# A change to a kernel

A Trainium2 kernel in raw Bass. Each change is traced through the code before it is run; then its result is given, and at the end why.

## The inputs

From the reference program:

~~~python
kernel_name = 'mk_macaron_d2_jaxref_r8_7b9735'
~~~

The reference program's inputs, by name, type and shape:

~~~text
L0_attn_x: float32 [1, 2048, 128]
L0_attn_wq: float32 [128, 128]
L0_attn_bq: float32 [128]
L0_attn_wk: float32 [128, 128]
L0_attn_bk: float32 [128]
L0_attn_wv: float32 [128, 128]
L0_attn_bv: float32 [128]
L0_attn_wo: float32 [128, 128]
L0_attn_bo: float32 [128]
L0_attn_qn_w: float32 [8]
L0_attn_kn_w: float32 [8]
L0_ffn_gate_w: float32 [8, 128]
L0_ffn_gate_b: float32 [8]
L0_ffn_w1: float32 [8, 512, 128]
L0_ffn_b1: float32 [8, 512]
L0_ffn_w2: float32 [8, 128, 512]
L0_ffn_b2: float32 [8, 128]
L1_attn_A_log: float32 [64]
L1_attn_D: float32 [128]
L1_attn_C_re: float32 [128, 64]
L1_attn_C_im: float32 [128, 64]
L1_attn_log_dt: float32 [128]
L1_ffn_norm1_w: float32 [128]
L1_ffn_norm2_w: float32 [128]
L1_ffn_Wq: float32 [128, 128]
L1_ffn_Wdkv: float32 [64, 128]
L1_ffn_Wuk: float32 [128, 64]
L1_ffn_Wuv: float32 [128, 64]
L1_ffn_Wo: float32 [128, 128]
L1_ffn_ln_g: float32 [64]
L1_ffn_ln_b: float32 [64]
L1_ffn_gate_w: float32 [4, 128]
L1_ffn_gate_b: float32 [4]
L1_ffn_W1: float32 [4, 512, 128]
L1_ffn_b1: float32 [4, 512]
L1_ffn_W2: float32 [4, 128, 512]
L1_ffn_b2: float32 [4, 128]
~~~

## The kernel

This version passes the check below. Parts that the changes do not touch are left out, as marked.

~~~python
from contextlib import ExitStack
import concourse.bass as bass
from concourse import mybir
F32 = mybir.dt.float32
BF16 = mybir.dt.bfloat16
U32 = mybir.dt.uint32
ALU = mybir.AluOpType
ACT = mybir.ActivationFunctionType
AX = mybir.AxisListType
P = 128
T = 2048
NT = T // P
D = 128
NH = 16
HD = D // NH
# ... lines 16 to 21 stand in the diff
GT = 4
NG = NT // GT
GW = GT * P
SLOT = 64
# ... lines 26 to 30 left out
SLOTS = (NT + NE0 - 1) * P
HALF = HD // 2
STEP = D // 8
EXPERTS = (NE0, NE0, NE1, NE1)
TILES = tuple(NT + n - 1 for n in EXPERTS)
CHUNKS = tuple(-(-n // GT) for n in TILES)
# ... lines 37 to 40 left out
def on_all(ap, offset, n):
    return bass.AP(tensor=ap.tensor, offset=offset, ap=[[0, P], [1, n]])
# ... lines 43 to 48 left out
class Own:
    def __init__(self, sem):
        self.sem, self.n = sem, 0
    def up(self):
        self.n += 1
        return 1
def build(nc, ins, out, upto=6):
    with ExitStack() as ctx:
        pe, dve, act, pool, sp = nc.tensor, nc.vector, nc.scalar, nc.gpsimd, nc.sync
        def sb(name, shape, dt=F32):
            return ctx.enter_context(nc.sbuf_tensor(name, shape, dt))
# ... lines 60 to 66 stand in the diff
        mask_q, mask_k = sb("mask_q", [P, P], BF16), sb("mask_k", [P, P], BF16)
        pairs2 = sb("pairs2", [P, 32])
        numbers = sb("numbers", [P, 2 * NT + NE0 - 1], U32)
        token_number, no_token = numbers[:, 0:NT], numbers[:, NT:2 * NT + NE0 - 1]
# ... lines 71 to 101 stand in the diff
        alog_col, back_col, neg_back = (sb(n, [P, 1]) for n in ("alog_col", "back_col", "neg_back"))
        logdt_all, alog_all = window_mask[:].rearrange("p k w -> p (k w)"), bo[:, 0:NS]
# ... lines 104 to 118 stand in the diff
        stages = [0]
        def chain(instruction):
            instruction.then_inc(dve_step.sem, dve_step.up())
            dve.wait_ge(dve_step.sem, dve_step.n)
        def leave_stage():
            for e in (pe, dve, act, pool):
                e.drain().then_inc(stage_left, 1)
            stages[0] += 1
            for e in (pe, dve, act, pool, sp):
                e.wait_ge(stage_left, 4 * stages[0])
        x_view = ins["L0_attn_x"][0].rearrange("(i p) f -> p i f", p=P)
# ... lines 130 to 139 stand in the diff
                       (qk_w[:, 1, :], on_all(ins["L0_attn_kn_w"], 0, HD)), (wo0[:], ins["L0_attn_wo"]),
# ... lines 141 to 151 stand in the diff
            pool.wait_ge(pool_step.sem, pool_step.n)
        own_pool(pool.memset(ident[:], 0.0))
        own_pool(pool.affine_select(out=ident[:], in_=ident[:], compare_op=ALU.not_equal, fill=1.0, base=0, pattern=[[-1, P]],
                                    channel_multiplier=1))
        pool.tensor_copy(identb[:], ident[:]).then_inc(set_up, 1)
        pool.memset(mask_q[:], 0.0)
        pool.memset(mask_k[:], 0.0)
        pool.iota(numbers[:], pattern=[[P, 2 * NT + NE0 - 1]], base=0, channel_multiplier=1).then_inc(set_up, 1)
        pool.memset(above[:], 1.0)
        pool.memset(ones[:], 1.0).then_inc(set_up, 1)
        own_pool(pool.memset(pairs2[:], 0.0))
        pool.affine_select(out=above[:], in_=above[:], compare_op=ALU.is_ge, fill=0.0, base=-1, pattern=[[1, P]],
                           channel_multiplier=-1).then_inc(set_up, 1)
        pool.affine_select(out=mask_q[:], in_=mask_q[:], compare_op=ALU.is_ge, fill=MASKED, base=0, pattern=[[-1, P]],
                           channel_multiplier=1).then_inc(set_up, 1)
        pool.affine_select(out=mask_k[:], in_=mask_k[:], compare_op=ALU.is_ge, fill=MASKED, base=0, pattern=[[1, P]],
                           channel_multiplier=-1).then_inc(set_up, 1)
        for r in range(2):
            pool.wait_ge(set_up, 6 + r)
            pool.memset(pairs2[64 * r:64 * r + 64, r:r + 1], 1.0).then_inc(set_up, 1)
# ... lines 172 to 182 stand in the diff
            dve.wait_ge(dve_step.sem, dve_step.n)
            for i in group(g):
                dve.bn_aggr(meanvar[:, i, :], stats[:, i, :]).then_inc(dve_step.sem, dve_step.up())
            dve.wait_ge(dve_step.sem, dve_step.n)
            dve.tensor_scalar(rstd[:, rows_of(g)], meanvar[:, rows_of(g), 1], 1.0, EPS_LN, ALU.mult, ALU.add).then_inc(ln_var, 1)
# ... lines 188 to 204 left out
        def x_loaded(g):
            dve.wait_ge(x_in[g], 16)
        def x_kept(g):
# ... lines 208 to 214 left out
        def turn_rows_pe(f, src, ready, before, gate=None, n_exp=0, calls=0):
            def logits(g):
# ... lines 217 to 219 left out
                mm.then_inc(logits_made, 1)
# ... lines 221 to 231 left out
        def turn_rows_act(f, scale_col=None):
            for g in range(NG):
                act.wait_ge(fm_turned, NG * f + g + 1)
                src, dst = psum[:, 6 + g % 2, :], YT[:, cols_of(g)]
                if scale_col is None:
                    act.activation(dst, src, ACT.Copy).then_inc(fm_copied, 1)
                else:
                    act.activation(dst, src, ACT.Identity, scale=scale_col).then_inc(fm_copied, 1)
        def route_dve(c, gate_b, order):
            n_exp, n_tiles = EXPERTS[c], TILES[c]
            NE_T = NT * n_exp
            of_i = lambda v: v.rearrange("p (i e) -> p i e", e=n_exp)
            of_e = lambda v: v.rearrange("p (e i) -> p e i", e=n_exp)
# ... lines 245 to 251 stand in the diff
            chain(dve.tensor_tensor(eq, eq, order[:].unsqueeze(1).broadcast_to([P, NT, n_exp]), ALU.mult))
            chain(dve.tensor_reduce(best2, eq, AX.X, ALU.max))
            dve.tensor_tensor(hot, eq, bcast(best2, n_exp), ALU.is_equal).then_inc(hot_made, 1)
            dve.wait_ge(hot_made, c + 1)
            tot, run = small[:, 0, 0:NE_T], small[:, 1, 0:NE_T]
            count, padded, end, start, before = (small[:, 3, 16 * k:16 * k + n_exp] for k in range(5))
            dve.wait_ge(tot_made, c + 1)
            chain(dve.tensor_copy(of_e(tot), psum[:, 6, 0:NE_T].rearrange("p (i e) -> p e i", e=n_exp)))
            dve.tensor_tensor_scan(run, ones[:, 0:NE_T], tot, 0.0, ALU.mult, ALU.add).then_inc(dve_step.sem, dve_step.up())
            chain(dve.tensor_reduce(count, of_e(tot), AX.X, ALU.add))
            below = small[:, 5, 0:NE_T].rearrange("p (e s) -> p e s", e=n_exp)
            chain(dve.tensor_tensor(below, bcast(count, NT), tile_start[:, 0:NT].unsqueeze(1).broadcast_to([P, n_exp, NT]), ALU.is_gt))
            chain(dve.tensor_reduce(padded, below, AX.X, ALU.add))
            chain(dve.tensor_scalar(padded, padded, float(P), None, ALU.mult))
            chain(dve.tensor_tensor_scan(end, ones[:, 0:n_exp], padded, 0.0, ALU.mult, ALU.add))
            dve.tensor_tensor(start, end, padded, ALU.subtract).then_inc(dve_step.sem, dve_step.up())
            chain(dve.tensor_tensor(before, of_e(run)[:, :, NT - 1], count, ALU.subtract))
            dve.tensor_tensor(start, start, before, ALU.subtract).then_inc(dve_step.sem, dve_step.up())
            chain(dve.tensor_tensor(run, run, tot, ALU.subtract))
            chain(dve.tensor_tensor(of_e(run), of_e(run), bcast(start, NT), ALU.add))
            place = of_i(tot)
            dve.wait_ge(above_made, c + 1)
            chain(dve.tensor_tensor(place, of_i(psum[:, 7, 0:NE_T]), of_e(run).rearrange("p e i -> p i e"), ALU.add))
            chain(dve.tensor_tensor(place, place, hot, ALU.mult))
# ... lines 276 to 285 stand in the diff
                                    end[:, 0:n_exp - 1].unsqueeze(1).broadcast_to([P, n_tiles, n_exp - 1]), ALU.is_ge))
            chain(dve.tensor_reduce(small[:, 4, 32:32 + n_tiles], reached, AX.X, ALU.add))
            dve.tensor_copy(tile_expert[:, 0:n_tiles], small[:, 4, 32:32 + n_tiles]).then_inc(routed, 1)
            dve.wait_ge(routed, c + 1)
        def route_pe(c):
            NE_T = NT * EXPERTS[c]
# ... lines 292 to 323 stand in the diff
            for g in range(NG):
# ... lines 325 to 448 stand in the diff
        w_mean, w_root, w_scaled, w_weighed, w_part, w_copied, w_rows_turned, w_rows = (
            sem(n) for n in ("w_mean", "w_root", "w_scaled", "w_weighed", "w_part", "w_copied", "w_rows_turned", "w_rows"))
        w_bias_in, w_padded, v_shifted, v_padded = (sem(n) for n in ("w_bias_in", "w_padded", "v_shifted", "v_padded"))
# ... lines 452 to 455 left out
        def windowed_attention(n, f, x_ready):
# ... lines 457 to 478 left out
            def project_pool():
# ... lines 480 to 483 left out
                for g in range(NG):
                    rows = heads(raws[g % 2][:, 1, :, :])
# ... lines 486 to 489 left out
            def project_pe():
# ... lines 491 to 504 left out
                def to_slots(g):
                    pe.wait_ge(w_part, 6 * g + 6)
                    pe.wait_ge(w_copied, 6 * g + 6)
                    for k, src in enumerate((split_q, split_k)):
                        src = src.rearrange("p (i h) s -> p i (h s)", i=GT)
                        for i in range(GT):
                            r = 8 * g + GT * k + i
                            half = psum[:, 4 + r % 2, :].bitcast(BF16).rearrange("p (a t) -> p a t", a=8)
# ... lines 513 to 525 left out
            def project_act():
# ... lines 527 to 534 left out
                for k in range(NG + 4):
# ... lines 536 to 551 left out
                    if 0 <= k - 4:
                        for r in range(8 * (k - 4), 8 * (k - 4) + 8):
                            base = (k - 4) * GW + (r % GT) * P
                            dst = keys[:, :, W + base:W + base + P] if r % 8 >= GT else queries[:, :, base:base + P]
# ... lines 556 to 558 left out
            def project_dve():
# ... lines 560 to 570 left out
                def head_normed(g):
# ... lines 572 to 576 left out
                    rows = heads(raws[g % 2][:, 0, :, :])
                    chain(dve.tensor_tensor(rows, rows, qk_w[:, 0, :].unsqueeze(1).broadcast_to([P, GT * NH, HD]), ALU.mult))
                def split(g):
                    dve.wait_ge(w_padded, 1)
                    for k, (dst, parts) in enumerate(((split_q, Q_PARTS), (split_k, K_PARTS))):
                        src = heads(raws[g % 2][:, k, :, :])
# ... lines 583 to 586 left out
                        for m in range(3):
                            dve.tensor_copy(part_of(dst, parts[m][0]), src).then_inc(w_part, 1)
                            dve.wait_ge(w_part, 6 * g + 3 * k + m + 1)
                            if m < 2:
                                chain(dve.tensor_tensor(rest, src, part_of(dst, parts[m][0]), ALU.subtract))
                                src = rest
# ... lines 593 to 742 left out
            def project_out_dve():
                dve.wait_ge(f_x, 1)
                for g in range(NG):
                    dve.wait_ge(f_projected, g + 1)
                    dst = X[:, rows_of(g), :]
                    dve.tensor_tensor(dst, psum[:, 4 + g % 2, :].rearrange("p (i d) -> p i d", i=GT), dst, ALU.add).then_inc(f_added, 1)
# ... lines 749 to 751 left out
            pool.tensor_tensor(X[:, :, :], X[:, :, :], bo[:].unsqueeze(1).broadcast_to([P, NT, D]), ALU.add).then_inc(f_x, 1)
# ... lines 753 to 762 left out
            sem(n) for n in ("l_padded", "l_rotated", "l_part", "l_copied", "l_keys_turned", "l_keys_act", "l_keys_dve"))
        q_projected, q_raw, q_split = sem("q_projected"), sem("q_raw"), sem("q_split")
# ... lines 765 to 770 stand in the diff
        ORDER = [(0, 0), (0, 1)] + [(g, hq) for g in (1, 2, 3) for hq in range(4)] + [(0, 2), (0, 3)]
        UNITS, LEAD, N_PROB = len(ORDER), 9, 6
# ... lines 773 to 802 left out
        def latent_prepare(B, n, x_ready):
# ... lines 804 to 815 left out
            def prepare_pe():
                def turn_rows(g):
                    if g >= 2:
                        pe.wait_ge(q_raw, 2 * GT * B + g - 1)
                    for k, i in enumerate(group(g)):
                        pe.wait_ge(l_rows, NT * B + i + 1)
                        mm = pe.transpose(psum[:, 6 + g % 2, k * P:(k + 1) * P], ACC[:, i, :], ident[:])
                    mm.then_inc(l_turned, 1)
# ... lines 824 to 855 left out
                def turn_keys(g):
                    pe.wait_ge(l_part, 12 * B + 3 * g + 3)
                    pe.wait_ge(l_copied, 12 * B + 3 * g + 3)
                    rows = split_k.rearrange("p (i h) s -> p i (h s)", i=GT)
                    for i in range(GT):
# ... lines 861 to 864 left out
                        half = psum[:, i, :].bitcast(BF16).rearrange("p (a t) -> p a t", a=8)
# ... lines 866 to 882 left out
            def prepare_act():
# ... lines 884 to 904 left out
                for k in range(NG + 10):
# ... lines 906 to 911 left out
                    if 0 <= k - 6 < NG:
                        act.wait_ge(l_lat_turned, NG * B + k - 5)
                        act.activation(lat_t[:, cols_of(k - 6)], psum[0:KV, 4 + k % 2, :], ACT.Identity, bias=ln_gb[:, 1:2],
                                       scale=ln_gb[:, 0:1]).then_inc(l_lat_t, 1)
# ... lines 916 to 1060 left out
        def latent_attention(B, far):
# ... lines 1062 to 1195 left out
            def attention_act():
# ... lines 1197 to 1200 left out
                for event in events:
# ... lines 1202 to 1212 left out
                    elif kind in ("plain", "shift"):
                        if kind == "plain" and x >= 2:
                            act.wait_ge(a_max_put, dve_base + number["max", (x - 2, 4 * TILES_OF[x - 2] - 1)] + 1)
                        dst = (plain_q if kind == "plain" else shift_q)[x % 2]
# ... lines 1217 to 1237 left out
            def attention_dve():
                dve.wait_ge(l_lat_t, NG * B + NG)
                dve.memset(psum[:, O_BANK, :], 0.0).then_inc(a_cleared, 1)
                for event in events:
# ... lines 1242 to 1255 left out
                    elif kind == "out":
# ... lines 1257 to 1259 left out
                        dst = ACC[:, rows_of(g), 4 * hq * HD:(4 * hq + 4) * HD].rearrange("p i (h d) -> p i h d", h=4)
                        dve.tensor_tensor(dst, back_[:, :, :, 0:HD], bcast(inv_sum, HD), ALU.mult).then_inc(a_max_got, 1)
                        dve.wait_ge(a_max_got, dve_base + number[event] + 1)
                    elif kind == "project":
                        dst = Y[:, rows_of(x), :]
                        dve.tensor_tensor(dst, bank.rearrange("p (i d) -> p i d", i=GT), dst, ALU.add).then_inc(a_max_got, 1)
            def attention_pool():
                def chain_shift(v):
                    g, hq = ORDER[v]
                    heads = split_of(g).rearrange("p (i h) s -> p i h s", i=GT)[:, :, 4 * hq:4 * hq + 4, :]
                    src, rem = (t.rearrange("p (i h) -> p i h", i=GT) for t in (shift, part_))
                    pool.wait_ge(a_least, units + v + 1)
                    for k in range(2):
                        own_pool(pool.tensor_copy(heads[:, :, :, 48 + k], src))
                        own_pool(pool.tensor_tensor(rem, src, heads[:, :, :, 48 + k], ALU.subtract))
                        src = rem
# ... lines 1276 to 1283 left out
                def times_c(q):
# ... lines 1285 to 1287 left out
                    pool.tensor_tensor(E_far[:, s, :], E_far[:, s, :], bcast(c_pair[:, s], P + 1), ALU.mult).then_inc(far_scaled, 1)
                    pool.wait_ge(far_scaled, q + 1)
                tiles_after = {2: (2, (0, 1)), 3: (2, (2, 3)), 6: (3, (0, 1)), 7: (3, (2, 3))}
                if far:
                    pool.wait_ge(pair_made, 2)
                    pool.memset(zero, 0.0)
                    pool.tensor_scalar(logdt_pair[:], logdt_pair[:], alog_col[:, 0:1], -1.0, ALU.mult, ALU.mult).then_inc(rates_made, 1)
                    pool.wait_ge(rates_made, 1)
                for v in range(UNITS):
# ... lines 1297 to 1300 left out
                            next_query(g, i)
                    if far and v in (8, 10):
                        times_c(v - 8)
# ... lines 1304 to 1309 stand in the diff
                for q in range(4):
                    sp.dma_start(bass.AP(tensor=taps.tensor, offset=2 * q * 2 * P, ap=[[2 * P, 2], [8 * 2 * P, 16], [1, P]]),
                                 take(92 * K, T)[32 * q:32 * q + 2, :].rearrange("p (s x) -> p s x", s=16)).then_inc(taps_out, 16)
                sp.dma_start(taps[:, P:2 * P], zero).then_inc(taps_out, 16)
                sp.wait_ge(taps_out, 80)
# ... lines 1315 to 1321 left out
        def latent_block(B, n, c, f, x_ready, far):
# ... lines 1323 to 1325 left out
            dve.tensor_scalar(rstd[:, :], rstd[:, :], 1.0 / D, EPS_RMS, ALU.mult, ALU.add).then_inc(o_mean, 1)
            act.wait_ge(o_mean, B + 1)
            act.activation(rstd[:, :], rstd[:, :], ACT.Sqrt).then_inc(o_root, 1)
            dve.wait_ge(o_root, B + 1)
# ... lines 1330 to 1342 stand in the diff
                    dve.scalar_tensor_tensor(out=X[:, rows_of(g), :], in0=Y[:, rows_of(g), :], scalar=0.5, in1=X[:, rows_of(g), :],
                                             op0=ALU.mult, op1=ALU.add).then_inc(dve_step.sem, dve_step.up())
                    dve.wait_ge(dve_step.sem, dve_step.n)
                if far and s == 7:
                    dve.tensor_scalar(neg_back[:], back_col[:], -1.0, None, ALU.mult).then_inc(neg_made, 1)
                    dve.wait_ge(rates_made, 3)
                    dve.wait_ge(taps_out, 80)
                if far and 0 <= s - 9 < D // STEP:
                    m = STEP * (s - 9)
                    dve.tensor_tensor(b_in[:, m:m + STEP, :], bcast(logdt_all[:, m:m + STEP], NS),
                                      alog_all.unsqueeze(1).broadcast_to([P, STEP, NS]), ALU.mult).then_inc(near_made, 1)
            def toep_in_of(m):
                return toep[:, m:m + STEP, :], bass.AP(tensor=taps.tensor, offset=m * 2 * P, ap=[[1, P], [2 * P, STEP], [1, P]])
            def beside_act(s):
                if far and s == 0:
                    act.wait_ge(taps_out, 80)
                    for m in range(STEP, D, 2 * STEP):
                        dst, src = toep_in_of(m)
                        act.dma_start(dst, src).then_inc(toep_in, 16)
# ... lines 1362 to 1366 left out
                if far and 0 <= s - 9 < D // STEP:
                    part = b_in[:, STEP * (s - 9):STEP * (s - 8), :]
# ... lines 1369 to 1375 stand in the diff
                    dst, src = toep_in_of(m)
                    sp.dma_start(dst, src).then_inc(toep_in, 16)
# ... lines 1378 to 1382 left out
        def state_space(n, x_ready):
            state_in, states, mult = (take(k * K, 64 * C17) for k in (96, 101, 106))
            v3 = lambda t: t.rearrange("p (a c) -> p a c", a=64)
            ysb = [ACC[:, 4 * i:4 * i + 4, :] for i in range(4)]
            layer_norm(n, x_ready)
            def ssm_pool():
# ... lines 1389 to 1396 stand in the diff
                    pe.wait_ge(r_rows, k + 1)
                    if k >= 2:
                        pe.wait_ge(r_added, k - 1)
                    for qd in range(4):
                        mm = pe.transpose(psum[:, 4 + k % 2, qd * P:(qd + 1) * P], ysb[k % 4][:, qd, :], ident[:])
# ... lines 1402 to 1431 left out
            def ssm_dve():
# ... lines 1433 to 1440 left out
                for k in range(8):
                    dve.wait_ge(r_turned, k + 1)
                    dst = X[:, :, 16 * k:16 * k + 16]
# ... lines 1444 to 1479 left out
def kernel(**inputs):
# ... lines 1481 to 1489 left out
    for k, (w1, b1, w2, ne) in enumerate((("L0_ffn_w1", "L0_ffn_b1", "L0_ffn_w2", NE0), ("L1_ffn_W1", "L1_ffn_b1", "L1_ffn_W2", NE1))):
# ... lines 1491 to 1502 left out
    lay("order0", np.tile(np.arange(NE0, 0, -1, dtype=f), (P, 1)))
# ... lines 1504 to 1506 left out
    first = ok & ((np.arange(P)[:, None] >= W) | (col >= W))
    lay("window_mask", np.stack([np.where(first, 0, MASKED), np.where(ok, 0, MASKED)], axis=1).astype(f))
    half = HD // 2
# ... lines 1510 to 1514 left out
    lay("tile_start", np.tile(P * np.arange(NT + NE0 - 1, dtype=f), (P, 1)))
# ... lines 1516 to 1519 left out
    ins = {n: nc.dram_tensor(f"in_{n}", v.shape, mybir.dt.from_np(v.dtype), kind="ExternalInput").ap() for n, v in a.items()}
# ... lines 1521 to 1525 left out
~~~

## The check

Each version is built for the chip and then run in the instruction-level simulator with its race detector on. The run must end, and the outputs must be finite and agree with the reference within bounds. A version can fail by a data race, a semaphore race, a deadlock, NaN or inf, wrong values, a read of memory that it has not written, or a refusal by the build. The simulator fills memory that was never written with NaN and refuses most reads of bytes that still belong to an earlier tile.

## Change 1, to the kernel above

~~~diff
--- before.py
+++ after.py
@@ -16,6 +16,7 @@
 W = 32
 HID = 512
 HC = HID // P
+HB = HID + HC
 NE0, NE1 = 8, 4
 KV = 64
 NS = 64
@@ -60,7 +61,9 @@
         def sem(name):
             return ctx.enter_context(nc.semaphore(name))
         psum = ctx.enter_context(nc.psum_tensor("psum", [P, 8, GW], F32))
-        X, Y, ACC = (sb(n, [P, NT, D]) for n in ("X", "Y", "ACC"))
+        X, Yn, ACCn = sb("X", [P, NT, D]), sb("Yn", [P, NT, D + 1]), sb("ACCn", [P, NT, D + 1])
+        Y, ACC = Yn[:, :, 0:D], ACCn[:, :, 0:D]
+        number_in = lambda rows: rows[:, :, D:D + 1].bitcast(U32)
         YT = sb("YT", [P, T])
         ident, identb = sb("ident", [P, P]), sb("identb", [P, P], BF16)
         ones, above = sb("ones", [P, P]), sb("above", [P, P])
@@ -71,31 +74,29 @@
         stats, meanvar, rstd = sb("stats", [P, NT, 6]), sb("meanvar", [P, NT, 2]), sb("rstd", [P, NT])
         small = sb("small", [P, 8, P])
         big_w = sb("big_w", [P, 64 * 129])
-        w1_0 = big_w[:, 0:NE0 * HID].rearrange("p (e h) -> p e h", e=NE0)
-        w2_0 = big_w[:, NE0 * HID:2 * NE0 * HID].rearrange("p (e c d) -> p e c d", e=NE0, c=HC)
+        w1_0 = big_w[:, 0:NE0 * HB].rearrange("p (e h) -> p e h", e=NE0)
+        w2_0 = big_w[:, NE0 * HB:NE0 * (HB + HID)].rearrange("p (e c d) -> p e c d", e=NE0, c=HC)
         E_far = big_w[:, :].rearrange("p (a x) -> p a x", a=64)
-        w4 = sb("w4", [P, 2 * NE1 * HID])
-        w1_1 = w4[:, 0:NE1 * HID].rearrange("p (e h) -> p e h", e=NE1)
-        w2_1 = w4[:, NE1 * HID:2 * NE1 * HID].rearrange("p (e c d) -> p e c d", e=NE1, c=HC)
+        w4 = sb("w4", [P, NE1 * (HB + HID)])
+        w1_1 = w4[:, 0:NE1 * HB].rearrange("p (e h) -> p e h", e=NE1)
+        w2_1 = w4[:, NE1 * HB:NE1 * (HB + HID)].rearrange("p (e c d) -> p e c d", e=NE1, c=HC)
         arena = sb("arena", [P, 112 * K])
         def take(start, n, dt=F32):
             part = arena[:, start:start + n]
             return part if dt is F32 else part.bitcast(dt)
         hidden_flat = take(96 * K, 4096)
-        sorted_rows = nc.dram_tensor("sorted_rows", (SLOTS, D), F32).ap()
+        sorted_rows = [nc.dram_tensor(f"sorted_rows{c}", (SLOTS, D + 1), F32).ap() for c in range(4)]
         made_rows = nc.dram_tensor("made_rows", (T + SLOTS, D), F32).ap()
-        slot_row = nc.dram_tensor("slot_row", (SLOTS, 1), U32).ap()
         taps = nc.dram_tensor("taps", (D, 2 * P), F32).ap()
-        numbers_view = slot_row.rearrange("(p s) o -> p (s o)", p=P)
-        number_place = sb("number_place", [P, 2, NT], U32)
-        row_of_slot = sb("row_of_slot", [P, NT + NE0 - 1], U32)
         slot = sb("slot", [P, NT], U32)
         tile_expert = sb("tile_expert", [P, NT + NE0 - 1], mybir.dt.int32)
         gate0, gateb0, order0 = (sb(n, [P, NE0]) for n in ("gate0", "gateb0", "order0"))
         gate1, gateb1, order1 = (sb(n, [P, NE1]) for n in ("gate1", "gateb1", "order1"))
+        b1_0, b1_1 = sb("b1_0", [P, NE0 * HC]), sb("b1_1", [P, NE1 * HC])
         tile_start = sb("tile_start", [P, NT + NE0 - 1])
         wqkv, wqd, wukv = sb("wqkv", [P, 3 * D]), sb("wqd", [P, D + KV]), sb("wukv", [KV, 2 * D])
-        wo0, wo1, bo, skip_d = (sb(n, [P, D]) for n in ("wo0", "wo1", "bo", "skip_d"))
+        wo0, wo1, bo = (sb(n, [P, D]) for n in ("wo0", "wo1", "bo"))
+        skip_d = wqkv[:, 0:D]
         qk_w, norm_w, ln_gb = sb("qk_w", [P, 2, HD]), sb("norm_w", [P, 2]), sb("ln_gb", [KV, 2])
         window_mask, rope = sb("window_mask", [P, 2, 2 * W]), sb("rope", [P, 2, NT, HD])
         c_pair, logdt_pair, decay = (sb(n, [P, 64]) for n in ("c_pair", "logdt_pair", "decay"))
@@ -104,15 +105,16 @@
         toep = take(0, D * P).rearrange("p (m x) -> p m x", m=D)
         b_in = take(64 * K, D * NS).rearrange("p (m n) -> p m n", m=D)
         x_in = [sem(f"x_in{g}") for g in range(NG)]
-        const_in, moe0_in, blanked, set_up, stage_left = (sem(n) for n in ("const_in", "moe0_in", "blanked", "set_up", "stage_left"))
+        const_in, gate_in, moe0_in, set_up, stage_left = (sem(n) for n in ("const_in", "gate_in", "moe0_in", "set_up", "stage_left"))
+        blanked = [sem(f"blanked{c}") for c in range(4)]
         dve_step, pool_step = Own(sem("dve_step")), Own(sem("pool_step"))
         ln_var, ln_root, ln_normed = sem("ln_var"), sem("ln_root"), sem("ln_normed")
         fm_turned, fm_copied, logits_made = sem("fm_turned"), sem("fm_copied"), sem("logits_made")
         hot_made, tot_made, above_made, slots_made, routed = (sem(n) for n in ("hot_made", "tot_made", "above_made", "slots_made", "routed"))
-        no_token_out, rows_out, numbers_out, numbers_back = (sem(n) for n in ("no_token_out", "rows_out", "numbers_out", "numbers_back"))
+        rows_out, w1_set = sem("rows_out"), sem("w1_set")
         tile_in = [sem(f"tile_in{q}") for q in range(max(CHUNKS))]
-        x_turned, x_copied, layer1_made, pre_made = (sem(n) for n in ("x_turned", "x_copied", "layer1_made", "pre_made"))
-        hid_turned, hid_made, layer2_made, row_made = (sem(n) for n in ("hid_turned", "hid_made", "layer2_made", "row_made"))
+        x_turned, x_copied, layer1_made, layer2_made = (sem(n) for n in ("x_turned", "x_copied", "layer1_made", "layer2_made"))
+        hid_act, hid_dve, row_made = (sem(n) for n in ("hid_act", "hid_dve", "row_made"))
         rows_made = [sem(f"rows_made{k}") for k in range(2)]
         made_in = [sem(f"made_in{g}") for g in range(NG)]
         bias0_in, bias1_in = sem("bias0_in"), sem("bias1_in")
@@ -130,10 +132,16 @@
         out_view = out[0].rearrange("(i p) f -> p i f", p=P)
         for g in range(NG):
             sp.dma_start(X[:, rows_of(g), :], x_view[:, rows_of(g), :]).then_inc(x_in[g], 16)
-        moe0_loads = ((gate0[:], ins["gate0"]), (gateb0[:], on_all(ins["L0_ffn_gate_b"], 0, NE0)), (tile_start[:], ins["tile_start"]),
-                      (order0[:], ins["order0"]), (w1_0, ins["w1_0"]), (w2_0, ins["w2_0"]))
+        gate_loads = ((gate0[:], ins["gate0"]), (gateb0[:], on_all(ins["L0_ffn_gate_b"], 0, NE0)), (tile_start[:], ins["tile_start"]),
+                      (order0[:], ins["order0"]))
+        for dst, src in gate_loads:
+            act.dma_start(dst, src).then_inc(gate_in, 16)
+        GATE_IN = 16 * len(gate_loads)
+        hidden_major = lambda b, n_exp: bass.AP(tensor=b.tensor, offset=0, ap=[[1, P], [HID, n_exp], [P, HC]])
+        moe0_loads = ((b1_0[:], hidden_major(ins["L0_ffn_b1"], NE0)), (w1_0[:, :, 0:HID], ins["w1_0"]), (w2_0, ins["w2_0"]))
+        act.wait_ge(x_in[NG - 1], 16)
         for dst, src in moe0_loads:
-            act.dma_start(dst, src).then_inc(moe0_in, 16)
+            act.dma_start(dst, src, allow_slow_non_contiguous=True).then_inc(moe0_in, 16)
         MOE0_IN = 16 * len(moe0_loads)
         pair_of = lambda r: bass.AP(tensor=ins["logdt_pair"].tensor, offset=64 * r, ap=[[0, 64], [1, 64]])
         const_loads = ((wqkv[:], ins["wqkv"]), (qk_w[:, 0, :], on_all(ins["L0_attn_qn_w"], 0, HD)),
@@ -141,11 +149,10 @@
                        (bo[:], on_all(ins["L0_attn_bo"], 0, D)), (window_mask[:], ins["window_mask"]), (gate1[:], ins["gate1"]),
                        (gateb1[:], on_all(ins["L1_ffn_gate_b"], 0, NE1)), (order1[:], ins["order1"]), (norm_w[:], ins["norm_w"]),
                        (ln_gb[:], ins["ln_gb"]), (wqd[:], ins["wqd"]), (wukv[:], ins["wukv"]), (wo1[:], ins["wo1"]),
-                       (rope[:], ins["rope"]), (skip_d[:], on_all(ins["L1_attn_D"], 0, D)), (c_pair[:], ins["c_pair"]),
+                       (rope[:], ins["rope"]), (c_pair[:], ins["c_pair"]),
                        (logdt_pair[0:64, :], pair_of(0)), (logdt_pair[64:128, :], pair_of(1)), (alog_col[0:64, :], ins["alog_col"]),
-                       (alog_col[64:128, :], ins["alog_col"]), (back_col[:], ins["back_col"]), (w1_1, ins["w1_1"]), (w2_1, ins["w2_1"]))
-        for dst, src in const_loads:
-            sp.dma_start(dst, src).then_inc(const_in, 16)
+                       (alog_col[64:128, :], ins["alog_col"]), (back_col[:], ins["back_col"]), (b1_1[:], hidden_major(ins["L1_ffn_b1"], NE1)),
+                       (w1_1[:, :, 0:HID], ins["w1_1"]), (w2_1, ins["w2_1"]))
         CONST_IN = 16 * len(const_loads)
         def own_pool(instruction):
             instruction.then_inc(pool_step.sem, pool_step.up())
@@ -172,11 +179,21 @@
         SET_UP = 8
         blank = take(64 * K, D)
         dve.memset(blank, 0.0).then_inc(dve_step.sem, dve_step.up())
+        pe.wait_ge(set_up, SET_UP)
+        def blank_rows(c):
+            slots = sorted_rows[c].rearrange("(s p) d -> p s d", p=P)[:, 0:TILES[c], :]
+            sp.dma_start(slots[:, :, 0:D], blank.unsqueeze(1).broadcast_to([P, TILES[c], D])).then_inc(blanked[c], 16)
+            sp.dma_start(slots[:, :, D:D + 1].bitcast(U32), no_token[:, 0:TILES[c]].unsqueeze(2),
+                         allow_slow_non_contiguous=True).then_inc(blanked[c], 16)
         sp.wait_ge(dve_step.sem, dve_step.n)
-        sp.dma_start(sorted_rows.rearrange("(s p) d -> p s d", p=P),
-                     blank.unsqueeze(1).broadcast_to([P, NT + NE0 - 1, D])).then_inc(blanked, 16)
-        pe.wait_ge(set_up, SET_UP)
         sp.wait_ge(set_up, SET_UP)
+        blank_rows(0)
+        for dst, src in const_loads:
+            sp.dma_start(dst, src, allow_slow_non_contiguous=True).then_inc(const_in, 16)
+        for c in range(1, 4):
+            blank_rows(c)
+        dve.wait_ge(set_up, SET_UP)
+        dve.tensor_copy(number_in(Yn), token_number.unsqueeze(2))
         def ln_statistics(n, g):
             for i in group(g):
                 dve.bn_stats(stats[:, i, :], X[:, i, :]).then_inc(dve_step.sem, dve_step.up())
@@ -245,7 +262,7 @@
             log, eq, hot = (of_i(small[:, k, 0:NE_T]) for k in range(3))
             best, best2 = small[:, 3, 0:NT], small[:, 4, 0:NT]
             dve.wait_ge(logits_made, NG * (c + 1))
-            dve.wait_ge(const_in if n_exp == NE1 else moe0_in, CONST_IN if n_exp == NE1 else MOE0_IN)
+            dve.wait_ge(const_in if n_exp == NE1 else gate_in, CONST_IN if n_exp == NE1 else GATE_IN)
             chain(dve.tensor_tensor(log, of_i(psum[:, 5, 0:NE_T]), gate_b[:].unsqueeze(1).broadcast_to([P, NT, n_exp]), ALU.add))
             chain(dve.tensor_reduce(best, log, AX.X, ALU.max))
             chain(dve.tensor_tensor(eq, log, bcast(best, n_exp), ALU.is_ge))
@@ -276,10 +293,6 @@
             chain(dve.tensor_reduce(best2, place, AX.X, ALU.add))
             dve.tensor_copy(slot[:], best2).then_inc(slots_made, 1)
             dve.wait_ge(slots_made, c + 1)
-            low, high = number_place[:, 0, :], number_place[:, 1, :]
-            dve.tensor_scalar(low, slot[:], P - 1, None, ALU.bitwise_and).then_inc(dve_step.sem, dve_step.up())
-            chain(dve.tensor_scalar(high, slot[:], P.bit_length() - 1, None, ALU.logical_shift_right))
-            chain(dve.scalar_tensor_tensor(out=low, in0=low, scalar=float(NT + NE0 - 1), in1=high, op0=ALU.mult, op1=ALU.add))
             past = n_tiles * (n_exp - 1)
             reached = (small[:, 7, 0:past] if past <= P else hidden_flat[:, 0:past]).rearrange("p (s e) -> p s e", e=n_exp - 1)
             chain(dve.tensor_tensor(reached, bcast(tile_start[:, 0:n_tiles], n_exp - 1),
@@ -292,32 +305,30 @@
             pe.wait_ge(hot_made, c + 1)
             pe.matmul(psum[:, 6, 0:NE_T], ones[:], small[:, 2, 0:NE_T], start=True, stop=True).then_inc(tot_made, 1)
             pe.matmul(psum[:, 7, 0:NE_T], above[:], small[:, 2, 0:NE_T], start=True, stop=True).then_inc(above_made, 1)
-        more = hidden_flat[:, 0:(NE0 - 1) * D].rearrange("p (s d) -> p s d", d=D)
+        more = hidden_flat[:, 0:(NE0 - 1) * (D + 1)].rearrange("p (s d) -> p s d", d=D + 1)
         xt = [hidden_flat[:, 1024 + GW * k:1024 + GW * k + GW] for k in range(2)]
-        pre = [hidden_flat[:, 2048 + GW * k:2048 + GW * k + GW] for k in range(2)]
+        made = [hidden_flat[:, 2048 + GW * k:2048 + GW * k + GW].rearrange("p (s d) -> p s d", d=D) for k in range(2)]
         hid = [small[:, 4 * k:4 * k + 4, :] for k in range(2)]
-        made = [hidden_flat[:, 3072 + GW * k:3072 + GW * k + GW].rearrange("p (s d) -> p s d", d=D) for k in range(2)]
-        sorted_view = sorted_rows.rearrange("(s p) d -> p s d", p=P)
+        first = [YT[:, 1024 * k:1024 * k + HB] for k in range(2)]
+        b2_1 = hidden_flat[:, 400:400 + NE1 * D]
         made_view = made_rows[0:T, :].rearrange("(s p) d -> p s d", p=P)
+        def sorted_tile(s):
+            return ACCn[:, s:s + 1, :] if s < NT else more[:, s - NT:s - NT + 1, :]
         def chunk(c, q):
             return range(GT * q, min(GT * q + GT, TILES[c]))
         def rows_done(c, q, k):
             return 16 * sum(len(chunk(cc, qq)) for cc in range(c + 1) for qq in range(CHUNKS[cc]) if qq % 2 == k and (cc < c or qq <= q))
         def moe_sp(c):
-            n_tiles = TILES[c]
-            sp.wait_ge(logits_made, NG * (c + 1))
-            sp.dma_start(numbers_view, no_token).then_inc(no_token_out, 16)
             if EXPERTS[c] == NE1:
-                sp.dma_start(hidden_flat[:, (NE1 - 1) * D:(2 * NE1 - 1) * D], on_all(ins["L1_ffn_b2"], 0, NE1 * D)).then_inc(bias1_in, 16)
-                sp.dma_start(YT[:], on_all(ins["L1_ffn_b1"], 0, NE1 * HID)).then_inc(bias1_in, 16)
+                sp.wait_ge(slots_made, c + 1)
+                sp.dma_start(b2_1, on_all(ins["L1_ffn_b2"], 0, NE1 * D)).then_inc(bias1_in, 16)
             sp.wait_ge(rows_out, 256 * (c + 1))
             sp.wait_ge(routed, c + 1)
+            sorted_view = sorted_rows[c].rearrange("(s p) d -> p s d", p=P)
             for q in range(CHUNKS[c]):
                 lo, hi = chunk(c, q)[0], chunk(c, q)[-1] + 1
-                dst = ACC[:, lo:hi, :] if hi <= NT else more[:, lo - NT:hi - NT, :]
+                dst = ACCn[:, lo:hi, :] if hi <= NT else more[:, lo - NT:hi - NT, :]
                 sp.dma_start(dst, sorted_view[:, lo:hi, :]).then_inc(tile_in[q], 16)
-            sp.wait_ge(numbers_out, 256 * (c + 1))
-            sp.dma_start(row_of_slot[:], numbers_view).then_inc(numbers_back, 16)
         def made_back_sp(c):
             for k in range(2):
                 sp.wait_ge(rows_made[k], rows_done(c, CHUNKS[c] - 1, k))
@@ -325,124 +336,135 @@
                 sp.dma_start(ACC[:, rows_of(g), :], made_view[:, rows_of(g), :]).then_inc(made_in[g], 16)
         def moe_pool(c, rows):
             pool.wait_ge(slots_made, c + 1)
-            if c == 0:
-                pool.wait_ge(blanked, 16)
+            pool.wait_ge(blanked[c], 32)
             for i in range(NT):
-                pool.indirect_dma_start(sorted_rows, bass.IndirectOffsetOnAxis(slot[:, i:i + 1], 0), rows[:, i, :],
+                pool.indirect_dma_start(sorted_rows[c], bass.IndirectOffsetOnAxis(slot[:, i:i + 1], 0), rows[:, i, :],
                                         None).then_inc(rows_out, 16)
-            pool.wait_ge(no_token_out, 16 * (c + 1))
-            pool.wait_ge(routed, c + 1)
-            for i in range(NT):
-                pool.indirect_dma_start(slot_row, bass.IndirectOffsetOnAxis(number_place[:, 0, i:i + 1], 0), token_number[:, i:i + 1],
-                                        None).then_inc(numbers_out, 16)
-            pool.wait_ge(numbers_back, 16 * (c + 1))
             for s in range(TILES[c]):
                 q = s // GT
+                if s % GT == 0:
+                    pool.wait_ge(tile_in[q], 16 * (c + 1))
                 pool.wait_ge(row_made, TILES_BEFORE[c] + s + 1)
-                pool.indirect_dma_start(made_rows, bass.IndirectOffsetOnAxis(row_of_slot[:, s:s + 1], 0), made[q % 2][:, s % GT, :],
-                                        None).then_inc(rows_made[q % 2], 16)
-        def moe_pe(c, w1, w2):
+                pool.indirect_dma_start(made_rows, bass.IndirectOffsetOnAxis(number_in(sorted_tile(s))[:, 0, :], 0),
+                                        made[q % 2][:, s % GT, :], None).then_inc(rows_made[q % 2], 16)
+        def moe_pe(c, w2):
             n_exp, n_tiles, tb, cb = EXPERTS[c], TILES[c], TILES_BEFORE[c], CHUNKS_BEFORE[c]
-            flat1, flat2 = w1.rearrange("p e h -> p (e h)"), w2.rearrange("p e c d -> p (e c d)")
+            flat2 = w2.rearrange("p e c d -> p (e c d)")
             expert = {}
             def turn_rows(q):
                 pe.wait_ge(tile_in[q], 16 * (c + 1))
                 if q:
                     pe.wait_ge(x_copied, cb + q)
                 for k, s in enumerate(chunk(c, q)):
-                    src = ACC[:, s, :] if s < NT else more[:, s - NT, :]
-                    mm = pe.transpose(psum[:, 6, k * P:(k + 1) * P], src, ident[:])
+                    mm = pe.transpose(psum[:, 6, k * P:(k + 1) * P], sorted_tile(s)[:, 0, 0:D], ident[:])
                 mm.then_inc(x_turned, 1)
             def layer1(s):
-                if s % GT == 0:
-                    turn_rows(s // GT)
                 pe.wait_ge(x_copied, cb + s // GT + 1)
-                pe.wait_ge(routed, c + 1)
+                pe.wait_ge(w1_set, tb + s + 1)
                 if s >= 2:
-                    pe.wait_ge(pre_made, tb + s - 1)
-                expert[s] = pe.value_load(tile_expert[0:1, s:s + 1], min_val=0, max_val=n_exp - 1)
-                pe.matmul(psum[:, s % 2, :], xt[s // GT % 2][:, (s % GT) * P:(s % GT + 1) * P],
-                          flat1[:, bass.ds(expert[s] * HID, HID)], start=True, stop=True).then_inc(layer1_made, 1)
-            def turn_hidden(s):
-                pe.wait_ge(pre_made, tb + s + 1)
-                if s >= 2:
-                    pe.wait_ge(hid_made, tb + s - 1)
+                    pe.wait_ge(hid_act, tb + s - 1)
+                    pe.wait_ge(hid_dve, tb + s - 1)
                 for k in range(HC):
-                    mm = pe.transpose(psum[:, 2 + s % 2, k * P:(k + 1) * P], pre[s % 2][:, k * P:(k + 1) * P], ident[:])
-                mm.then_inc(hid_turned, 1)
+                    mm = pe.matmul(psum[:, s % 2, k * P:(k + 1) * P], first[s % 2][:, k * P:(k + 1) * P],
+                                   xt[s // GT % 2][:, (s % GT) * P:(s % GT + 1) * P], start=True, stop=True)
+                mm.then_inc(layer1_made, 1)
             def layer2(s):
-                pe.wait_ge(hid_made, tb + s + 1)
+                pe.wait_ge(hid_act, tb + s + 1)
+                pe.wait_ge(hid_dve, tb + s + 1)
                 if s >= 2:
                     pe.wait_ge(row_made, tb + s - 1)
                 for k in range(HC):
                     mm = pe.matmul(psum[:, 4 + s % 2, 0:D], hid[s % 2][:, k, :], flat2[:, bass.ds(expert[s] * HID + k * P, D)],
                                    start=(k == 0), stop=(k == HC - 1))
                 mm.then_inc(layer2_made, 1)
-            for s in range(n_tiles + 2):
+            turn_rows(0)
+            pe.wait_ge(routed, c + 1)
+            for s in range(n_tiles + 1):
                 if s < n_tiles:
                     layer1(s)
-                if 0 <= s - 1 < n_tiles:
-                    turn_hidden(s - 1)
-                if 0 <= s - 2:
-                    layer2(s - 2)
+                    expert[s] = pe.value_load(tile_expert[0:1, s:s + 1], min_val=0, max_val=n_exp - 1)
+                if s:
+                    layer2(s - 1)
+                if s % GT == GT - 2 and s // GT + 1 < CHUNKS[c]:
+                    turn_rows(s // GT + 1)
         def moe_act(c, scale_col, beside=x_kept):
             n_tiles, tb, cb = TILES[c], TILES_BEFORE[c], CHUNKS_BEFORE[c]
-            for s in range(n_tiles + 2):
-                if s < n_tiles and s % GT == 0:
-                    q, n = s // GT, len(chunk(c, s // GT)) * P
-                    act.wait_ge(x_turned, cb + q + 1)
-                    if q >= 2:
-                        act.wait_ge(layer1_made, tb + GT * (q - 1))
-                    if scale_col is None:
-                        act.activation(xt[q % 2][:, 0:n], psum[:, 6, 0:n], ACT.Copy).then_inc(x_copied, 1)
-                    else:
-                        act.activation(xt[q % 2][:, 0:n], psum[:, 6, 0:n], ACT.Identity, scale=scale_col).then_inc(x_copied, 1)
-                if 0 <= s - 1 < n_tiles:
-                    act.wait_ge(hid_turned, tb + s)
-                    if s >= 3:
-                        act.wait_ge(layer2_made, tb + s - 2)
-                    act.activation(hid[(s - 1) % 2], psum[:, 2 + (s - 1) % 2, :].rearrange("p (c t) -> p c t", c=HC),
-                                   ACT.Relu).then_inc(hid_made, 1)
+            def copy_rows(q):
+                n = len(chunk(c, q)) * P
+                act.wait_ge(x_turned, cb + q + 1)
+                if scale_col is None:
+                    act.activation(xt[q % 2][:, 0:n], psum[:, 6, 0:n], ACT.Copy).then_inc(x_copied, 1)
+                else:
+                    act.activation(xt[q % 2][:, 0:n], psum[:, 6, 0:n], ACT.Identity, scale=scale_col).then_inc(x_copied, 1)
+            copy_rows(0)
+            for s in range(n_tiles):
+                act.wait_ge(layer1_made, tb + s + 1)
+                if s >= 2:
+                    act.wait_ge(layer2_made, tb + s - 1)
+                for k in range(HC // 2):
+                    half = act.activation(hid[s % 2][:, k, :], psum[:, s % 2, k * P:(k + 1) * P], ACT.Relu,
+                                          bias=first[s % 2][:, HID + k:HID + k + 1])
+                half.then_inc(hid_act, 1)
+                if s % GT == GT - 2 and s // GT + 1 < CHUNKS[c]:
+                    copy_rows(s // GT + 1)
                 beside(s)
-        def moe_dve(c, b1, b2, bias_in, bias_count, beside=x_kept):
+        def moe_dve(c, w1, b2, bias_in, bias_count, beside=x_kept):
             n_exp, n_tiles, tb = EXPERTS[c], TILES[c], TILES_BEFORE[c]
+            flat1 = w1.rearrange("p e h -> p (e h)")
             expert = {}
+            def set_first(s):
+                expert[s] = dve.value_load(tile_expert[0:1, s:s + 1], min_val=0, max_val=n_exp - 1)
+                if s >= 2:
+                    dve.wait_ge(layer1_made, tb + s - 1)
+                    dve.wait_ge(hid_act, tb + s - 1)
+                dve.tensor_copy(first[s % 2], flat1[:, bass.ds(expert[s] * HB, HB)]).then_inc(w1_set, 1)
+            def add_bias(r):
+                q = r // GT
+                dve.wait_ge(layer2_made, tb + r + 1)
+                if q >= 2 or c:
+                    dve.wait_ge(rows_made[q % 2], rows_done(c, q - 2, q % 2))
+                dve.tensor_tensor(made[q % 2][:, r % GT, :], psum[:, 4 + r % 2, 0:D], b2[:, bass.ds(expert[r] * D, D)],
+                                  ALU.add).then_inc(row_made, 1)
+            if EXPERTS[c] == NE0:
+                dve.wait_ge(moe0_in, MOE0_IN)
+            if c in (0, 2):
+                chain(dve.tensor_copy(w1[:, :, HID:HB], (b1_1 if c else b1_0)[:].rearrange("p (e k) -> p e k", k=HC)))
+            set_first(0)
+            set_first(1)
             dve.wait_ge(bias_in, bias_count)
-            for s in range(n_tiles + 2):
-                if s < n_tiles:
-                    dve.wait_ge(layer1_made, tb + s + 1)
-                    if s >= 2:
-                        dve.wait_ge(hid_turned, tb + s - 1)
-                    expert[s] = dve.value_load(tile_expert[0:1, s:s + 1], min_val=0, max_val=n_exp - 1)
-                    dve.tensor_tensor(pre[s % 2], psum[:, s % 2, :], b1[:, bass.ds(expert[s] * HID, HID)], ALU.add).then_inc(pre_made, 1)
-                if 0 <= s - 2:
-                    r = s - 2
-                    q = r // GT
-                    dve.wait_ge(layer2_made, tb + r + 1)
-                    if q >= 2 or c:
-                        dve.wait_ge(rows_made[q % 2], rows_done(c, q - 2, q % 2))
-                    dve.tensor_tensor(made[q % 2][:, r % GT, :], psum[:, 4 + r % 2, 0:D], b2[:, bass.ds(expert[r] * D, D)],
-                                      ALU.add).then_inc(row_made, 1)
+            for s in range(n_tiles):
+                dve.wait_ge(layer1_made, tb + s + 1)
+                if s >= 2:
+                    dve.wait_ge(layer2_made, tb + s - 1)
+                for k in range(HC // 2, HC):
+                    half = dve.tensor_scalar(hid[s % 2][:, k, :], psum[:, s % 2, k * P:(k + 1) * P],
+                                             first[s % 2][:, HID + k:HID + k + 1], 0.0, ALU.add, ALU.max)
+                half.then_inc(hid_dve, 1)
+                dve.wait_ge(hid_dve, tb + s + 1)
+                if s + 2 < n_tiles:
+                    set_first(s + 2)
+                if s:
+                    add_bias(s - 1)
                 beside(s)
+            add_bias(n_tiles - 1)
         def leave_moe(c):
             for e in (pe, act, dve, pool):
                 for k in range(2):
                     e.wait_ge(rows_made[k], rows_done(c, CHUNKS[c] - 1, k))
         def macaron_ffn(c, f, n, x_ready):
             layer_norm(n, x_ready)
-            b1, b2 = take(0, NE0 * HID), take(NE0 * HID, NE0 * D)
-            act.dma_start(b1, on_all(ins["L0_ffn_b1"], 0, NE0 * HID)).then_inc(bias0_in, 16)
+            b2 = take(0, NE0 * D)
             act.dma_start(b2, on_all(ins["L0_ffn_b2"], 0, NE0 * D)).then_inc(bias0_in, 16)
-            pe.wait_ge(moe0_in, MOE0_IN)
+            pe.wait_ge(gate_in, GATE_IN)
             turn_rows_pe(f, Y, ln_normed, NT * n, gate0, NE0)
             turn_rows_act(f)
             route_dve(c, gateb0, order0)
             route_pe(c)
             moe_sp(c)
-            moe_pool(c, Y)
-            moe_pe(c, w1_0, w2_0)
+            moe_pool(c, Yn)
+            moe_pe(c, w2_0)
             moe_act(c, None)
-            moe_dve(c, b1, b2, bias0_in, 32 * (c + 1))
+            moe_dve(c, w1_0, b2, bias0_in, 16 * (c + 1))
             made_back_sp(c)
             leave_moe(c)
         w_turned, w_yt, w_projected, w_raw, w_values, w_squared = (sem(n) for n in ("w_turned", "w_yt", "w_projected", "w_raw", "w_values", "w_squared"))
@@ -765,6 +787,7 @@
         a_put, a_got, a_max_put, a_max_got = (sem(n) for n in ("a_put", "a_got", "a_max_put", "a_max_got"))
         a_least, a_chained, a_weighed, a_took, a_cleared = (sem(n) for n in ("a_least", "a_chained", "a_weighed", "a_took", "a_cleared"))
         o_squared, o_mean, o_root, o_rows = (sem(n) for n in ("o_squared", "o_mean", "o_root", "o_rows"))
+        skip_in = sem("skip_in")
         back_in, rates_in, pair_made, rates_made, far_made, far_scaled, taps_out, toep_in, neg_made, near_made, near_exp = (
             sem(n) for n in ("back_in", "rates_in", "pair_made", "rates_made", "far_made", "far_scaled", "taps_out", "toep_in",
                              "neg_made", "near_made", "near_exp"))
@@ -1304,6 +1327,7 @@
                         times_c(v - 7)
             def attention_sp():
                 sp.dma_start(back, ins["back"]).then_inc(back_in, 16)
+                sp.dma_start(skip_d, on_all(ins["L1_attn_D"], 0, D)).then_inc(skip_in, 16)
                 sp.dma_start(logdt_all, on_all(ins["L1_attn_log_dt"], 0, D)).then_inc(rates_in, 16)
                 sp.dma_start(alog_all, on_all(ins["L1_attn_A_log"], 0, NS)).then_inc(rates_in, 16)
                 sp.wait_ge(a_got, act_base + number["states", 3] + 1)
@@ -1330,13 +1354,15 @@
             chain(dve.reciprocal(rstd[:, :], rstd[:, :]))
             for i in range(NT):
                 dve.tensor_scalar(ACC[:, i, :], Y[:, i, :], rstd[:, i:i + 1], None, ALU.mult).then_inc(o_rows, 1)
+            dve.tensor_copy(number_in(ACCn), token_number.unsqueeze(2)).then_inc(dve_step.sem, dve_step.up())
+            dve.wait_ge(dve_step.sem, dve_step.n)
             turn_rows_pe(f, ACC, o_rows, NT * B, gate1, NE1)
             turn_rows_act(f, norm_w[:, 1:2])
             route_dve(c, gateb1, order1)
             route_pe(c)
             moe_sp(c)
-            moe_pool(c, ACC)
-            moe_pe(c, w1_1, w2_1)
+            moe_pool(c, ACCn)
+            moe_pe(c, w2_1)
             def beside_dve(s):
                 if 0 <= s - 3 < NG:
                     g = s - 3
@@ -1369,7 +1395,7 @@
                     act.wait_ge(near_made, s - 8)
                     act.activation(part, part, ACT.Exp, scale=neg_back[:, 0:1]).then_inc(near_exp, 1)
             moe_act(c, norm_w[:, 1:2], beside_act)
-            moe_dve(c, YT[:], hidden_flat[:, (NE1 - 1) * D:(2 * NE1 - 1) * D], bias1_in, 32 * (B + 1), beside_dve)
+            moe_dve(c, w1_1, b2_1, bias1_in, 16 * (B + 1), beside_dve)
             if far:
                 sp.wait_ge(taps_out, 80)
                 for m in range(0, D, 2 * STEP):
@@ -1389,8 +1415,9 @@
                 pool.memset(v3(state_in)[:, :, 0:1], 0.0)
                 pool.memset(v3(mult)[:, :, 0:1], 0.0).then_inc(r_padded, 1)
                 pool.tensor_copy(v3(mult)[:, :, 1:C17], bcast(decay[:], NT)).then_inc(r_decay, 1)
+                pool.wait_ge(skip_in, 16)
                 pool.wait_ge(ln_normed, NT * (n + 1))
-                own_pool(pool.tensor_tensor(ACC[:, :, :], Y[:, :, :], skip_d[:].unsqueeze(1).broadcast_to([P, NT, D]), ALU.mult))
+                own_pool(pool.tensor_tensor(ACC[:, :, :], Y[:, :, :], skip_d.unsqueeze(1).broadcast_to([P, NT, D]), ALU.mult))
                 pool.tensor_tensor(X[:, :, :], X[:, :, :], ACC[:, :, :], ALU.add).then_inc(r_skip, 1)
             def ssm_pe():
                 def turn_back(k):
~~~

### Trace

1. Hunks in order.
   - HB = 516.
   - Y and ACC become views of [P, 16, 129] buffers, with a token number in column 128.
   - w1_0 and w1_1 widen to HB per expert; b1_0 and b1_1 are new; skip_d aliases wqkv; there are four sorted_rows; slot_row, number_place and row_of_slot go.
   - Semaphores: gate_in, blanked[4], w1_set, hid_act and hid_dve are new; pre_made, hid_made, hid_turned and numbers_* go.
   - Loads are split into gate_loads, moe0_loads and const_loads; blank_rows(c) runs four times; DVE copies the numbers into Yn.
   - Route drops the number places.
   - The MoE streams change: layer 1 yields the transposed hidden in banks 0/1, ACT and DVE each take half, and `first` sits in YT.
   - skip_in, ACCn numbering in the latent block, and a wait in ssm_pool are added.

2. Space and bounds. NE0*(HB+HID) = 8*1028 = 8224, inside big_w's 8256. The two padded buffers add 64 B each per partition, w4 adds 64 B and the b1 buffers 192 B, while removing skip_d frees 512 B, so the total shrinks. `more` is 7*129 = 903 words, below xt at 1024. For four experts it uses 3*129 = 387, below b2_1 at 400, which ends at 912. `made` covers 2048 to 3072. No overlap among these.

3. Loads. Does PE still know w2_0 arrived, now that it waits only `gate_in`? DVE does `dve.wait_ge(moe0_in, MOE0_IN)` before set_first, whose w1_set PE awaits in layer1 ahead of layer2. The chain closes it. For c = 2, route_dve has waited CONST_IN, covering b1_1, w1_1 and w2_1. The b1 loads pair a [128, 32] destination with a [128, 8, 4] source; the element counts agree, and whether the builder equates these shapes is not shown.

4. Numbers. numbers[p, j] = 128j + p, so token columns give 0 to 2047 and no_token gives 2048 + slot, inside T + SLOTS. Can Yn's column 128 be read before it is written? `dve.tensor_copy(number_in(Yn), ...)` precedes all routing on DVE, and the pool waits slots_made from a later DVE instruction. ACCn is overwritten by chunk loads, but the latent block copies the numbers again before route. Pool reads sorted_tile(s)'s offsets after `pool.wait_ge(tile_in[q], 16 * (c + 1))`, and made_back_sp rewrites ACC only after rows_made. These hold.

5. Blanks. blank_rows(0) through (3) are SP DMAs reading `blank`, 128 words at arena 64*K. Formerly the pool waited the single `blanked` in c = 0. Now `pool.wait_ge(blanked[c], 32)` waits each one only in its own c. Who orders blank_rows(3)'s read before a later write of arena 64*K? b_in starts at the same place, and beside_dve writes `b_in[:, m:m + STEP, :]` at s = 9 with m = 0 in a far block. If that is the c = 2 block (the caller is left out), blanked[3] has not been waited. A later SP DMA of tile_in on the queue does get waited. The Trainium skill says a later descriptor's completion on one queue of one DMA engine implies earlier ones finished reading, and that nothing orders across engines. Both transfers have 128 partitions outermost, so they plausibly use the same 16 engines. The read is then physically finished, though no semaphore says so. This remains a possible report by the detector. Windowed attention's use of that region is left out.

6. Counts, c = 0, tb = 0.
   - DVE sets first[0] and first[1], so w1_set = 2.
   - PE s = 0: x_copied 1, w1_set 1, four matmuls into bank 0, layer1_made 1.
   - PE s = 1: bank 1, layer1_made 2, then layer2(0) after hid_act and hid_dve reach 1.
   - DVE s = 0: hid_dve 1, then set_first(2) after hid_act 1, with its own hid_dve waited. s = 1: set_first(3), add_bias(0), row_made 1.
   - PE s = 2: hid_act and hid_dve at 1, w1_set 3; layer2(1); turn_rows(1) needs x_copied 1. ACT runs copy_rows(1) at its s = 2, giving x_copied 2 for layer1(4).
   - Middle, s = 10: turn_rows(3) needs x_copied 3, made at ACT's s = 6. copy_rows(3) overwrites xt[1], last read by layer1(7), and ACT has waited layer1_made 11.
   - Last: PE s = 23 runs layer2(22), which needs row_made 21 from add_bias(20) at DVE s = 21; add_bias(22) follows the loop. turn_rows happens at s = 2, 6, 10, 14, 18, making chunks 1 to 5 of 6. With 19 tiles, s = 18 stops since 5 is not below 5.
   No cycle appears.

7. Buffers. first[k] occupies YT 0:516 and 1024:1540. The logits reads of YT finish before `logits_made`, which route_dve waited. set_first(s+2) waits layer1_made, hid_act and hid_dve of s, all the readers. hid[s%2] is overwritten only after layer2_made tb+s-1. `small` is free after routed. b2_1 is loaded after slots_made, and only 4-expert calls use it, whose `reached` of 57 words lies in small. These close.

8. PSUM banks. After layer1(s), ACT does `act.wait_ge(layer1_made, tb + s + 1)` and reads psum[:, s%2, 0:256]. DVE waits the same value and reads psum[:, s%2, 256:512]. Does anything order the two? For s = 0 there is no further wait on either side beyond layer1_made 1. For s = 2 each adds only `layer2_made` tb+1. hid_act is taken by DVE only afterwards in set_first, and ACT never waits hid_dve. So both engines read bank s%2 over all 128 partitions at once. The Trainium skill states that ScalarE-read with VectorE-read on one bank and quadrant raises PSUM_COLLISION, disjoint columns included, and that colliding reads return wrong data. The same holds at s = 10 (bank 0) and s = 22 (bank 0). Every tile exposes it, and no line closes it. Whether the simulator's detector counts read against read is not shown.

9. Other banks. Layer 2 writes 4 + s%2 after row_made of s-2, and bank 6 alternates through x_turned and x_copied. Both are ordered. skip_d overwrites wqkv in the latent attention, whose printed use belonged to the earlier stage, and the pool waits `skip_in`.

10. Weighing. Semaphore counts, shapes and indices agree. Two places lack an order: the ACT and DVE reads of one PSUM bank at every tile, met first in c = 0, and the later blank reads against reuse of arena 64*K. The bank conflict ranks first, being present at every tile. The forecast is a data race of the bank-conflict kind. The main doubt is whether the detector treats two reads as a conflict and whether it credits queue order for the blanks; if it is lenient on both, the version passes.

Verdict before the run: it fails with a data race (chance of passing: 47 in 100).

### Result

The version failed with a data race.

~~~text
PsumBankConflict: PSUM bank conflict (core 0): Activation READ(psum) and the earlier DVE READ(psum) both use PSUM bank 0, partitions 0-31, and nothing orders them: the earlier instruction is DVE instruction #88 and engine Activation is only synchronized with DVE instructions through #85.
Prior Instruction I-1801 : DVE TensorScalarPtr out=[dt.float32@small_set+384:[[1024, 128], [1, 128]]] in=[dt.float32@psum_set+384:[[4096, 128], [1, 128]], dt.float32@YT_set+515:[[2048, 128], [1, 1]], 0] op0=AluOpType.add reverse0=False op1=AluOpType.max reverse1=False apply_transpose=False is_tensor_scalar_addr=False is_scalar_tensor_tensor=False is_tensor_tensor_scan=False negate_second_output=False  update:S[hid_dve]++1
Current Instruction I-1664 : ACT Activation wait:S[layer1_made]>=1 out=[dt.float32@small_set:[[1024, 128], [1, 128]]] in=[dt.float32@psum_set:[[4096, 128], [1, 128]], dt.float32@YT_set+512:[[2048, 128], [1, 1]], 1, 0] func=ActivationFunctionType.Relu 
~~~

## Trying a fix

Step 8 found it: DVE #88 (I-1801, on hid_dve) and Activation I-1664 (waiting layer1_made>=1) both read bank 0. A repair must separate or order these reads; `layer1` can place DVE's chunks in banks 2 and 3, freed with `turn_hidden`, keeping both halves concurrent.

~~~diff
--- before.py
+++ after.py
@@ -366,5 +366,5 @@
                     pe.wait_ge(hid_dve, tb + s - 1)
                 for k in range(HC):
-                    mm = pe.matmul(psum[:, s % 2, k * P:(k + 1) * P], first[s % 2][:, k * P:(k + 1) * P],
+                    mm = pe.matmul(psum[:, 2 * (k // (HC // 2)) + s % 2, k * P:(k + 1) * P], first[s % 2][:, k * P:(k + 1) * P],
                                    xt[s // GT % 2][:, (s % GT) * P:(s % GT + 1) * P], start=True, stop=True)
                 mm.then_inc(layer1_made, 1)
@@ -438,5 +438,5 @@
                     dve.wait_ge(layer2_made, tb + s - 1)
                 for k in range(HC // 2, HC):
-                    half = dve.tensor_scalar(hid[s % 2][:, k, :], psum[:, s % 2, k * P:(k + 1) * P],
+                    half = dve.tensor_scalar(hid[s % 2][:, k, :], psum[:, 2 + s % 2, k * P:(k + 1) * P],
                                              first[s % 2][:, HID + k:HID + k + 1], 0.0, ALU.add, ALU.max)
                 half.then_inc(hid_dve, 1)
~~~

ACT now reads banks 0/1 and DVE banks 2/3; layer 2 keeps 4/5 and the row turn keeps 6. PE reuses each pair only after `hid_act` and `hid_dve` of tile s-2, and at a call's start after `w1_set`, so no count changes. The remaining risk is a fault the early stop hid, chiefly the later blank reads of arena 64*K or a left-out use of a changed buffer. A pass is likelier than not. Chance of passing: 77 in 100.

The patched version passed the check.

The run confirms that ACT in banks 0/1 and DVE in banks 2/3 no longer meet; the patched version was not run on a chip. This cures the fault, since the two readers share no bank. No wait is added, and both halves may still overlap. It gives up banks 2 and 3 as spare space. The two hunks ran together, so neither is proven alone. The blank reads stayed unaltered, and the checker raised nothing there.

## Why change 1 failed

The message and the Trainium skill's PSUM page give the rule: ACT and DVE need an order on one bank and quadrant, even for two reads of disjoint columns. In the expert streams before the change, DVE alone read banks 0/1 and ACT alone read banks 2/3. A chip is liable to harm: the page reports `PSUM_COLLISION` and mostly wrong data, and here one semaphore releases both readers. On a chip. This kernel was not run on one.

The trace in hindsight. The forecast was right. Step 8 decided it, and its s = 0 case is the reported pair.

The result settles step 8's doubt: the checker does count read against read. The build went through, so step 3's question about the [128, 32] and [128, 8, 4] shapes closes too.

Step 5's suspicion, the `blank` reads against reuse of arena 64*K, rested on a left-out caller. Within one ring a later packet's write comes after an earlier packet's read, so the waited `tile_in` transfer likely covers them, if it runs on all the rings that the blank reads used. In that case step 5's words "no semaphore says so" are wrong: the count on `tile_in` says it. Step 10 still counted this flatly as a second place without an order, which the passing run does not bear out: the patched version leaves those lines alone and passed. Step 9's view of `wqkv` also leaned on left-out lines.

To carry over. When one engine's PSUM evacuation is split between ScalarE and VectorE, work out the bank of each half: halves that share a 32-partition quadrant need separate banks or an order between the readers, even for reads of disjoint columns, and a wait of both on the same matmul semaphore is no such order.
